# A change to a kernel

A Trainium2 kernel in Tile. Each change is traced through the code before it is run; then its result is given, and at the end why.

## The inputs

The reference program's inputs, by name, type and shape:

~~~text
L0_attn_hidden_states: float32 [8, 256, 128]
L0_attn_Wq: float32 [256, 128]
L0_attn_Wk: float32 [256, 128]
L0_attn_Wv: float32 [1024, 128]
L0_attn_Wo: float32 [128, 1024]
L0_attn_g_weight: float32 [64]
L0_ffn_gate_w: float32 [2, 128]
L0_ffn_w1: float32 [2, 128, 512]
L0_ffn_b1: float32 [2, 512]
L0_ffn_w2: float32 [2, 512, 128]
L0_ffn_b2: float32 [2, 128]
L0_ffn_sw1: float32 [128, 512]
L0_ffn_sb1: float32 [512]
L0_ffn_sw2: float32 [512, 128]
L0_ffn_sb2: float32 [128]
L1_attn_W_qkv: float32 [128, 384]
L1_attn_W_o: float32 [128, 128]
L1_ffn_Wg: float32 [8, 128]
L1_ffn_W1: float32 [8, 256, 128]
L1_ffn_W2: float32 [8, 256, 128]
L1_ffn_W3: float32 [8, 128, 256]
~~~

## The kernel

This version passes the check below. Parts that the changes do not touch are left out, as marked.

~~~python
import math
from contextlib import ExitStack
import numpy as np
import concourse.bass as bass
import concourse.tile as tile
from concourse import mybir
from concourse.masks import make_identity
from concourse._compat import with_exitstack
F32 = mybir.dt.float32
BF16 = mybir.dt.bfloat16
I32 = mybir.dt.int32
AF = mybir.ActivationFunctionType
ALU = mybir.AluOpType
AX = mybir.AxisListType
P = 128
B, T, D = 8, 256, 128
NT = B * T // P
TG = 4
NG = NT // TG
GW = TG * P
NH = 16
FD = 16
HD = 64
DH = 8
HID = 512
E, F = 8, 256
NFC = E * F // P
SN = 2 * TG + E - 1
SW = D + 2
SC = 3 * P
NEG = -1e30
LN_EPS = 1e-5
RMS_EPS = 1e-5
HEADS = [8 * f + 2 * i + j for f in range(2) for j in range(2) for i in range(4)]
S_GW, S_WG, S_B1, S_G, S_M2, S_END = 0, 2, 10, 22, 23, 25
C_COS, C_SIN, C_M2, C_M4, C_TRI, C_TWO, C_SEL, C_ONE, C_LOW, C_FULL, C_TILE, C_DEST, C_END = 0, 256, 512, 514, 518, 582, 614, 742, 746, 748, 752, 767, 775
# ... lines 37 to 83 left out
):
    nc = tc.nc
    early = ExitStack()
    dram = ctx.enter_context(tc.tile_pool(name="dram", bufs=1, space=bass.MemoryType.DRAM))
    cpool = ctx.enter_context(tc.tile_pool(name="const", bufs=1))
    xpool = ctx.enter_context(tc.tile_pool(name="x", bufs=6))
    gpool = ctx.enter_context(tc.tile_pool(name="group", bufs=2))
    hpool = ctx.enter_context(tc.tile_pool(name="hidden", bufs=4))
    spool = ctx.enter_context(tc.tile_pool(name="stat", bufs=4))
    first = ExitStack()
    w0pool = first.enter_context(tc.tile_pool(name="first", bufs=1, side="right"))
    layer0 = ExitStack()
    wpool = layer0.enter_context(tc.tile_pool(name="work", bufs=3))
    lpool = layer0.enter_context(tc.tile_pool(name="layer0", bufs=2))
    ps_a = early.enter_context(tc.tile_pool(name="ps_a", bufs=2, space=bass.MemoryType.PSUM))
    ps_m = early.enter_context(tc.tile_pool(name="ps_m", bufs=2, space=bass.MemoryType.PSUM))
    def m_bank(name):
        return ps_m.tile([P, 512], F32, tag="m", name=name)
    turns = [m_bank, m_bank]
    def bank(name):
        f = turns.pop(0)
        turns.append(f)
        return f(name)
    def load(src, cols, name, eng, pool=cpool):
        t = pool.tile([src.shape[0], cols], F32, tag=name, name=name, bufs=1)
        eng.dma_start(t, src)
        return t
    def load_x(g):
        t = xpool.tile([P, TG, D], F32, tag="x", name=f"x0_{g}")
        nc.sync.dma_start(
            t, x[g * GW : (g + 1) * GW, :].rearrange("(t p) d -> p t d", p=P)
        )
        return t
    def load_xt(g):
        t = lpool.tile([P, GW], F32, tag="xt", name=f"xt_{g}", bufs=NG)
        nc.sync.dma_start(t, xt[:, g * GW : (g + 1) * GW])
        return t
    xts = {0: load_xt(0)}
    wqk_sb = load(wqk, 512, "wqk", nc.scalar, lpool)
    sml = load(small, S_END, "sml", nc.gpsimd)
    cst = load(consts, C_END, "cst", nc.gpsimd)
    wv_sb = load(wv, 1024, "wv", nc.scalar, lpool)
    wo_raw = hpool.tile([P, 8 * D], F32, tag="hid", name="wo_raw")
    nc.scalar.dma_start(wo_raw, wo)
    xs = {0: load_x(0)}
    for g in range(1, NG):
        xts[g] = load_xt(g)
        xs[g] = load_x(g)
    w1_sb = load(w1, 3 * HID, "w1", nc.sync, w0pool)
    w2_sb = load(w2, 3 * HID, "w2", nc.sync, w0pool)
    b2_sb = load(b2, D, "b2", nc.gpsimd)
    wqkv_sb = load(wqkv, 3 * D, "wqkv", nc.gpsimd)
    wsw_sb = load(wsw, 2 * D, "wsw", nc.gpsimd)
    wo1_sb = load(wo1, D, "wo1", nc.gpsimd)
    ident = cpool.tile([P, P], F32, tag="ident", name="ident")
    make_identity(nc, ident)
    ident_bf = cpool.tile([P, P], BF16, tag="ident_bf", name="ident_bf")
    nc.vector.tensor_copy(ident_bf, ident)
    def blocks(name, inside, outside, lower):
        t = wpool.tile([P, SC], F32, tag="at", name=name)
        nc.gpsimd.memset(t, inside)
        for c in (0, 256):
            nc.gpsimd.affine_select(
                out=t[:, c : c + P],
                in_=t[:, c : c + P],
                compare_op=ALU.is_ge,
                fill=outside,
                base=0,
                pattern=[[-1 if lower else 1, P]],
                channel_multiplier=1 if lower else -1,
            )
        return t
    causal = lpool.tile([P, 2 * P], F32, tag="causal", name="causal", bufs=1)
    c1 = blocks("c1", 1.0, 0.0, False)
    for a in range(2):
        nc.vector.tensor_copy(causal[:, a * P : (a + 1) * P], c1[:, 0:P])
    neg = blocks("neg", 0.0, NEG, True)
    mask = cpool.tile([P, 4 * P], BF16, tag="mask", name="mask")
    for j in range(4):
        nc.vector.tensor_copy(mask[:, j * P : (j + 1) * P], neg[:, 0:P])
    before = cpool.tile([P, P], BF16, tag="before", name="before")
    nc.gpsimd.memset(before, 1.0)
    nc.gpsimd.affine_select(
        out=before,
        in_=before,
        compare_op=ALU.is_ge,
        fill=0.0,
        base=-1,
        pattern=[[1, P]],
        channel_multiplier=-1,
    )
    ones_bf = cpool.tile([P, P], BF16, tag="ones_bf", name="ones_bf")
    nc.gpsimd.memset(ones_bf, 1.0)
    slots = [
        dram.tile([SN * P, SW if g == NG - 1 else D], F32, tag=f"slots{g}", name=f"slots{g}")
        for g in range(NG)
    ]
    answers = [
        dram.tile(
            [2 * GW if g == NG - 1 else SN * P, D], F32, tag=f"answers{g}", name=f"answers{g}"
        )
        for g in range(NG)
    ]
    empty = cpool.tile([P, SW], F32, tag="empty", name="empty")
    nc.gpsimd.memset(empty, 0.0)
    nc.gpsimd.memset(empty[:, D + 1 : D + 2], 1e6)
    def emptied():
        for t in slots:
            nc.sync.dma_start(
                t.rearrange("(t p) w -> p t w", p=P),
                empty[:, : t.shape[1]].unsqueeze(1).broadcast_to([P, SN, t.shape[1]]),
            )
    def column(name, value):
        t = cpool.tile([P, 1], F32, tag=name, name=name)
        nc.gpsimd.memset(t, value)
        return t
    eps_ln = column("eps_ln", LN_EPS)
    eps_rms = column("eps_rms", RMS_EPS)
    rt_half = column("rt_half", math.sqrt(0.5))
    wo_sb = lpool.tile([P, 8, D], F32, tag="wo", name="wo_sb", bufs=1)
# ... lines 204 to 206 left out
    ones3 = cpool.tile([3, 1], F32, tag="ones3", name="ones3")
    nc.gpsimd.memset(ones3, 1.0)
    b2col = cpool.tile([P, 1], F32, tag="b2col", name="b2col")
    gcol = cpool.tile([P, 1], F32, tag="gcol", name="gcol")
    gdiff = cpool.tile([P, P], F32, tag="gdiff", name="gdiff")
    def network_constants():
        pb = bank("pb")
        nc.tensor.matmul(pb[:, 0:1], b2_sb, ones3, start=True, stop=True)
        nc.vector.tensor_copy(b2col, pb[:, 0:1])
        nc.vector.tensor_sub(gcol, sml[:, S_GW : S_GW + 1], sml[:, S_GW + 1 : S_GW + 2])
        nc.vector.tensor_copy(gdiff, gcol.broadcast_to([P, P]))
    def transposed(src, name, eng, pbank=None, dst=None):
        pt = (pbank or bank)(f"pt_{name}")
        for t in range(TG):
            nc.tensor.transpose(pt[:, t * P : (t + 1) * P], src[:, t, :], ident)
        if dst is None:
            dst = gpool.tile([P, GW], F32, tag="xT", name=f"xT_{name}")
        if eng is nc.scalar:
            nc.scalar.copy(dst, pt)
        else:
            nc.vector.tensor_copy(dst, pt)
        return dst
    def layernorm(r, name, y=None):
        return scaled_rows(r, name, spreads(r, name), y)
    def spreads(r, name):
        n = r.shape[1]
        mv = spool.tile([P, n, 2], F32, tag="mv", name=f"mv_{name}")
        for t in range(n):
            st = spool.tile([P, 6], F32, tag="bn", name=f"bn_{name}_{t}")
            nc.vector.bn_stats(st, r[:, t, :])
            nc.vector.bn_aggr(mv[:, t, :], st)
        sd = spool.tile([P, n], F32, tag="sd", name=f"sd_{name}")
        nc.scalar.activation(sd, mv[:, :, 1], AF.Sqrt, bias=eps_ln)
        rs = spool.tile([P, n], F32, tag="rs", name=f"rs_{name}")
        nc.vector.reciprocal(rs, sd)
        return mv, rs
    def scaled_rows(r, name, spread, y=None):
        mv, rs = spread
        n = r.shape[1]
        if y is None:
            y = xpool.tile([P, n, D], F32, tag="x", name=f"x_{name}")
        for t in range(n):
            nc.vector.tensor_scalar(
                y[:, t, :],
                r[:, t, :],
                mv[:, t, 0:1],
                rs[:, t : t + 1],
                ALU.subtract,
                ALU.mult,
            )
        return y
    SQ_SCALE = 0.25 * math.sqrt(0.5)
    def attention0():
        two = cst[:, C_TWO : C_TWO + 32]
        sel = cst[:, C_SEL : C_SEL + P]
        xsum = spool.tile([P, B], F32, tag="xsum", name="xsum", bufs=1)
        vsum = spool.tile([P, 8, B], F32, tag="vsum", name="vsum", bufs=1)
        rsT = [
            lpool.tile([P, 512], F32, tag=f"rsT{i}", name=f"rsT{i}", bufs=1) for i in range(2)
# ... lines 266 to 269 left out
        def project(g):
            xT = xts[g]
            qTs[g] = lpool.tile([P, 2, GW], F32, tag="qT", name=f"qT_{g}")
            kTs[g] = gpool.tile([P, 4, GW], F32, tag="kT", name=f"kT_{g}")
            vs[g] = [
                hpool.tile([P, 2, NH * HD], F32, tag="hid", name=f"v_{g}_{s}") for s in range(2)
            ]
            def queries(f):
                pq = bank(f"pq_{g}_{f}")
                nc.tensor.matmul(
                    pq, wqk_sb[:, f * P : (f + 1) * P], xT, start=True, stop=True
                )
                nc.scalar.copy(qTs[g][:, f, :], pq)
            def keys(f):
                pk = bank(f"pk_{g}_{f}")
                nc.tensor.matmul(
                    pk, wqk_sb[:, (2 + f) * P : (3 + f) * P], xT, start=True, stop=True
                )
                for j in range(2):
                    nc.vector.tensor_scalar_mul(
                        kTs[g][:, 2 * f + j, :], pk, sml[:, S_M2 + j : S_M2 + j + 1]
                    )
            def values(t, hf):
                pv = bank(f"pv_{g}_{t}_{hf}")
                w = slice(hf * 512, (hf + 1) * 512)
                nc.tensor.matmul(
                    pv, xT[:, t * P : (t + 1) * P], wv_sb[:, w], start=True, stop=True
                )
                nc.scalar.copy(vs[g][t // 2][:, t % 2, w], pv)
# ... lines 299 to 302 left out
            return out
        def sums():
            for g in range(NG):
                nc.vector.tensor_reduce(
# ... lines 307 to 323 left out
        def scores(n):
# ... lines 325 to 327 left out
            ps = ps_q.tile([P, 4, 512], F32, tag="q", name=f"s_{n}")
# ... lines 329 to 345 left out
            at = wpool.tile([P, 4, SC], F32, tag="at", name=f"at_{n}")
# ... lines 347 to 356 left out
        def attend0(n):
            b, s = n // 4, n % 4
            at, v = ats.pop(n), vs[b // 2][b % 2]
            py = ps_a.tile([P, 2, 2, P], F32, tag="a", name=f"py_{n}")
# ... lines 361 to 382 left out
            y = lpool.tile([P, 2, 2, P], F32, tag="y", name=f"y_{n}", bufs=15)
# ... lines 384 to 389 left out
            y2 = lpool.tile([P, 512], F32, tag="y2", name=f"y2_{n}", bufs=4)
# ... lines 391 to 393 left out
        def norms(b):
# ... lines 395 to 399 left out
            st = lpool.tile([P, 512], F32, tag="st", name=f"st_{b}", bufs=1)
            nc.vector.transpose(st, pm)
            sd = spool.tile([P, 16, 2], F32, tag="sdr", name=f"sdr_{b}")
# ... lines 403 to 411 left out
            rs = lpool.tile([P, 512], F32, tag="rs", name=f"rs_{b}", bufs=1)
            nc.vector.transpose(rs, rt)
            rs0[b] = rs
        def spread(b):
            rows = dram.tile([2, 4, 512], F32, tag="norms", name=f"nr_{b}", bufs=2)
            t = lpool.tile([P, 4, 512], F32, tag="bc", name=f"bc_{b}")
            for j in range(2):
                nc.sync.dma_start(rows[j], rs0[b][j:P:32, :])
            for j in range(2):
                nc.sync.dma_start(
                    t[j * HD : (j + 1) * HD], rows[j : j + 1].broadcast_to([HD, 4, 512])
                )
            for s in range(4):
                rs0[b, s] = t[:, s, :]
        def scaled(b, s):
            if b == B - 1:
                pb = bank(f"pbc_{b}{s}")
                r = slice(32 * s, 32 * s + 32)
                nc.tensor.matmul(pb, sel[r, :], rs0[b][r, :], start=True, stop=True)
            else:
                pb = rs0[b, s]
            yn = ys.pop(4 * b + s)
            nc.vector.tensor_mul(yn, yn, pb)
            ys[b, s] = yn.rearrange("p (c t) -> p c t", c=2)
        def outputs(b, q):
# ... lines 437 to 448 left out
            if t == 0:
                rs0["r", g] = gpool.tile([P, TG, D], F32, tag="r", name=f"r0_{g}")
# ... lines 451 to 454 left out
        def drain():
            both = lpool.tile([P, 2, GW], F32, tag="qT", name="x01_0")
            at = {"x0T": both[:, 0, :], "x1T": both[:, 1, :]}
            def buf(name, _):
                if name in at:
                    return at[name]
                return lpool.tile([P, GW], F32, tag="xt", name=f"h_{_}", bufs=NG)
            def f_bank(name):
                return ps_f.tile([P, 512], F32, tag="f", name=name)
            return ffn0(0, buf, f_bank, f_bank, lambda n: n % 2)
# ... lines 465 to 470 left out
        for n in range(n_steps + 8):
# ... lines 472 to 479 left out
            if n == n_steps:
                q_pool.close()
                ps_f = f_pool.enter_context(
                    tc.tile_pool(name="ps_f", bufs=4, space=bass.MemoryType.PSUM)
# ... lines 484 to 517 left out
    def ffn0(g, buf, pbank, obank, even):
        got, hq = {}, {}
        def turn():
            got["x"] = transposed(xs[g], f"f{g}", nc.scalar)
        def split():
            pd = bank(f"pd_{g}")
            nc.tensor.matmul(pd, gdiff, got["x"], start=True, stop=True)
            got[0] = buf("x0T", g)
            nc.vector.scalar_tensor_tensor(
                got[0], pd, 0.0, got["x"], ALU.is_ge, ALU.mult
            )
            got[1] = buf("x1T", g)
            nc.gpsimd.tensor_sub(got[1], got["x"], got[0])
        def up(n):
            k = (8 + n) % 12
            ph = pbank(f"ph_{g}_{n}")
            nc.tensor.matmul(
                ph,
                w1_sb[:, k * P : (k + 1) * P],
                got[("x", 0, 1)[n // 4]],
                start=True,
                stop=True,
            )
            h = hq[n] = buf("hq", f"{g}_{n}")
            bias = sml[:, S_B1 + k : S_B1 + k + 1]
            if even(n):
                nc.scalar.activation(h, ph, AF.Relu, bias=bias)
            else:
                nc.vector.tensor_scalar(h, ph, bias, 0.0, ALU.add, ALU.max)
        def down(n):
            k = (8 + n) % 12
            if n == 0:
                got["o"] = obank(f"pf_{g}")
            nc.tensor.matmul(
                got["o"],
                w2_sb[:, k * P : (k + 1) * P],
                hq.pop(n),
                start=(n == 0),
                stop=(n == 11),
            )
        def back():
            got["y"] = buf("hq", f"{g}_y")
            nc.scalar.activation(got["y"], got["o"], AF.Identity, bias=b2col)
        def ended():
            pt = pbank(f"pb_{g}")
            for t in range(TG):
                w = slice(t * P, (t + 1) * P)
                nc.tensor.transpose(pt[:, w], got["y"][:, w], ident)
            r = got["r"] = gpool.tile([P, TG, D], F32, tag="r", name=f"r1_{g}")
            nc.vector.tensor_add(r, pt.rearrange("p (t d) -> p t d", t=TG), xs[g])
            got["s"] = spreads(r, f"f{g}")
        def normed():
            xs[g] = scaled_rows(got["r"], f"f{g}", got["s"])
        out = [(turn,), (split,), (up, 0), (up, 1)]
        for n in range(2, 12):
            out += [(up, n), (down, n - 2)]
        return out + [(down, 10), (down, 11), (back,), (ended,), (normed,)]
    def in_line(lists):
        out = lists[0][:4]
        for i, pieces in enumerate(lists):
            body, ends = pieces[4:-2], pieces[-2:]
            if i + 1 < len(lists):
                after = lists[i + 1]
                body = body[:-4] + after[0:1] + body[-4:] + after[1:3]
                ends = ends[:1] + after[3:4] + ends[1:]
            out += body + ends
        return out
    def mid(name, g):
        return midpool.tile(
            [P, GW], F32, tag=name, name=f"{name}_{g}", bufs=3 if name == "hq" else 1
        )
    def o_bank(name):
        return ps_o.tile([P, 512], F32, tag="o", name=name)
    def a_bank(name):
        return ps_a.tile([P, 2, T], F32, tag="a", name=name).rearrange("p a t -> p (a t)")
    def q_banks(name):
        return ps_q.tile([P, 2, 512], F32, tag="q", name=name)
    def mid_done():
        nonlocal mpool
        mid_pools.close()
        first.close()
        mpool = ctx.enter_context(tc.tile_pool(name="layer2", bufs=2, side="right", reuse_waits="tile"))
        turns.append(o_bank)
    slot, later = [0], None
    slot_is, shares = {}, {}
    def second_half():
        fixed, queue = {}, []
        def at(s, *piece):
            fixed.setdefault(s, []).append(piece)
        nonlocal later
        later = at
        qms, prs, aug, ysb, yTs, pas, state, rs = {}, {}, {}, {}, {}, {}, {}, {}
        low, high = cst[:, C_LOW : C_LOW + 1], cst[:, C_LOW + 1 : C_LOW + 2]
        maxima = [
            lpool.tile([P, 2, P], F32, tag=f"mx{i}", name=f"mx{i}", bufs=1) for i in range(2)
        ]
        for t in maxima:
            nc.gpsimd.memset(t, 0.0)
        vaug = []
        for i in range(2):
            t = lpool.tile([P, TG, NH, 32], F32, tag=f"vaug{i}", name=f"vaug{i}", bufs=1)
            nc.gpsimd.memset(t, 1.0)
            vaug.append(t)
        rows = [slice(32 * i, 32 * i + 32) for i in range(4)]
        def pairs(name):
            return [
                ps_q.tile([P, 2, 512], F32, tag="q", name=f"{name}_{h}") for h in range(2)
            ]
        def inputs(g):
            rot = {}
            def turn():
                rot["x"] = transposed(xs[g], f"b{g}", nc.scalar)
                qT = lpool.tile([P, 2, GW], F32, tag="rq", name=f"rq_{g}")
                kT = gpool.tile([P, 4, GW], F32, tag="kT", name=f"kr_{g}")
                state[g] = qT, kT, vaug[g % 2]
            def rotated(n, part):
# ... lines 634 to 638 left out
                t = lpool.tile([P, 2, T], F32, tag="part", name=f"part_{g}_{n}{part}")
                nc.vector.scalar_tensor_tensor(
                    t,
                    pq.rearrange("p (s t) -> p s t", s=2),
                    1.0 / math.sqrt(DH) if n == 0 else 1.0,
                    cst[:, tab : tab + T].unsqueeze(1).broadcast_to([P, 2, T]),
                    ALU.mult,
                    ALU.mult,
                )
                rot[n, part] = t
                if part == 1:
                    full = lpool.tile([P, GW], F32, tag="rk", name=f"rk_{g}_{n}", bufs=1)
                    nc.gpsimd.tensor_add(
                        full.rearrange("p (s t) -> p s t", s=2), rot[n, 0], rot[n, 1]
                    )
                    rot[n] = full
            def masked(n):
                qT, kT, _ = state[g]
                if n == 0:
                    for j, rows_kept in enumerate((high, low)):
                        nc.scalar.activation(qT[:, j, :], rot[0], AF.Copy, scale=rows_kept)
                else:
                    for j in range(4):
                        nc.scalar.activation(
                            kT[:, j, :],
                            rot[1],
                            AF.Identity,
                            scale=cst[:, C_M4 + j : C_M4 + j + 1],
                            bias=cst[:, C_ONE + j : C_ONE + j + 1],
                        )
            def values():
                pv = bank(f"pw_{g}")
                for t in range(TG):
# ... lines 672 to 677 left out
                    )
                nc.scalar.copy(
                    vaug[g % 2][:, :, :, 0:DH].rearrange("p t h d -> p (t h) d"),
                    pv.rearrange("p (n d) -> p n d", d=DH),
# ... lines 682 to 738 left out
        def turn_maxima(b):
# ... lines 740 to 743 left out
            qms[b] = lpool.tile([P, 2, T], F32, tag="qm", name=f"qm_{b}")
# ... lines 745 to 753 left out
        def weights(b, part):
# ... lines 755 to 771 left out
            pr = hpool.tile([P, 4, 512], F32, tag="hid", name=f"pr_{b}{part}")
# ... lines 773 to 787 left out
        def attend1(b, j):
            va = state[b // 2][2]
            t, jp, jj = 2 * (b % 2), j // 2, j % 2
            if jj == 0:
                pas[b] = ps_a.tile([P, 2, T], F32, tag="a", name=f"pa_{b}{jp}")
# ... lines 793 to 804 left out
            if j == 0:
                ysb[b] = lpool.tile([P, 4, T], F32, tag="ya", name=f"ya_{b}", bufs=1)
            if jj == 1:
                nc.scalar.copy(ysb[b][:, 2 * jp : 2 * jp + 2, :], pa)
        def turned(b, q):
# ... lines 810 to 815 left out
            den = spool.tile([P, NH, 1], F32, tag="den", name=f"den_{b}{q}")
            nc.vector.reciprocal(den, heads[:, :, DH : DH + 1])
            if q == 0:
                aug[b] = lpool.tile([P, 2, D], F32, tag="y1", name=f"y1_{b}")
# ... lines 820 to 824 left out
        def back1(b):
            y = aug.pop(b)
            pt = bank(f"pyu_{b}")
            for q in range(2):
                nc.tensor.transpose(pt[:, q * P : (q + 1) * P], y[:, q, :], ident)
            yTs[b] = lpool.tile([P, T], F32, tag="y1T", name=f"y1T_{b}")
            nc.scalar.copy(yTs[b], pt[:, :T])
        def ended1(b):
# ... lines 833 to 843 left out
            if s == 0:
                rs[g] = gpool.tile([P, TG, D], F32, tag="r", name=f"r2_{g}")
# ... lines 846 to 852 left out
        def normed1(g, spread):
            pay = None
            if g == NG - 1:
                pay = [
                    route.tile([P, TG, SW], F32, tag=f"pay{r}", name=f"pay{g}{r}", bufs=1)
                    for r in range(2)
                ]
                xs[g] = scaled_rows(rs[g], f"b{g}", spread, pay[0][:, :, 0:D])
                nc.scalar.copy(pay[1][:, :, 0:D], xs[g])
            else:
                xs[g] = scaled_rows(rs[g], f"b{g}", spread)
            routed(g, pay, 12 * g + 22)
        nets = {}
        def routed(g, pay, s):
            turn, scores, chances, count, places = gates(g, xs[g], pay)
            def placed():
                slot_is[g], nets[g] = places()
            late = g == NG - 1
            for i, piece in zip((1, 2, 3, 4, 5) if late else (2, 3, 4, 5, 7), (turn, scores, count, placed, chances)):
                at(s + i, piece)
            for t in range(TG):
                at(s + (6 + t // 2 if late else 8 + t), sent, g, pay, t)
            at(s + (9 if late else 12), begun, g)
        def sent(g, pay, t):
            for r in range(2):
                i = nc.gpsimd.indirect_dma_start(
                    out=slots[g],
                    out_offset=bass.IndirectOffsetOnAxis(
                        ap=slot_is[g][:, t, r : r + 1], axis=0
                    ),
                    in_=pay[r][:, t, :] if pay else xs[g][:, t, :],
                    in_offset=None,
                )
                apart(i, f"slots{g}")
        def begun(g):
            queue.extend(networks(g, nets[g]))
# ... lines 889 to 899 left out
        while s < 6 * B or fixed or queue:
# ... lines 901 to 925 left out
            while n > 0 and queue:
                f, *a = queue.pop(0)
                n -= f(*a) is not False
            if 1 <= k <= 4 and 0 <= b - 1 < B:
                attend1(b - 1, k - 1)
            s += 1
    def gates(g, x3, pay):
        got = {}
        def turn():
            dst = route.tile([P, GW], F32, tag="gT", name=f"gT_{g}", bufs=1)
            got["xT"] = transposed(x3, f"g{g}", nc.scalar, dst=dst)
        def scores():
            pg = bank(f"pe_{g}")
            for t in range(TG):
                nc.tensor.matmul(
                    pg[:, E * t : E * (t + 1)],
                    got["xT"][:, t * P : (t + 1) * P],
                    sml[:, S_WG : S_WG + E],
                    start=True,
                    stop=True,
                )
            got["ranks"] = ranks(g, pg)
        def count():
            got["counts"] = counts(g, got["ranks"][2])
        return (
            turn,
            scores,
            lambda: chances(g, *got["ranks"], pay),
            count,
            lambda: places(g, got["counts"], got["ranks"][3]),
        )
    def ranks(g, pg):
        s = spool.tile([P, TG, E], F32, tag="gs", name=f"gs_{g}")
# ... lines 959 to 962 left out
        gt = spool.tile(shape, F32, tag="gt", name=f"gt_{g}", bufs=1)
        nc.vector.tensor_tensor(gt, other, own, ALU.is_gt)
        ge = spool.tile(shape, F32, tag="ge", name=f"ge_{g}", bufs=1)
        nc.vector.tensor_tensor(ge, other, own, ALU.is_ge)
        ge_f = ge.rearrange("p t a b -> p t (a b)")
        nc.vector.tensor_mul(
            ge_f,
            ge_f,
            cst[:, C_TRI : C_TRI + E * E].unsqueeze(1).broadcast_to([P, TG, E * E]),
        )
        nc.vector.tensor_max(gt, gt, ge)
        rank = spool.tile([P, TG, E], F32, tag="rank", name=f"rank_{g}")
        nc.vector.tensor_reduce(rank, gt, AX.X, ALU.add)
        chosen = route.tile([P, TG + 1, E], BF16, tag="chosen", name=f"chosen_{g}")
        nc.gpsimd.memset(chosen[:, TG, :], 0.0)
        nc.vector.tensor_single_scalar(chosen[:, 0:TG, :], rank, 2.0, op=ALU.is_lt)
        ranked = route.tile([P, TG, 2, E], F32, tag="ranked", name=f"ranked_{g}")
# ... lines 980 to 982 left out
    def chances(g, s, rank, chosen, ranked, pay):
        top = spool.tile([P, TG, 1], F32, tag="top", name=f"top_{g}")
        nc.vector.tensor_reduce(top, s, AX.X, ALU.max)
        nc.vector.tensor_sub(s, s, top.broadcast_to([P, TG, E]))
        ex = spool.tile([P, TG, E], F32, tag="ex", name=f"ex_{g}")
        nc.scalar.activation(ex, s, AF.Exp)
        num = spool.tile([P, TG, E], F32, tag="num", name=f"num_{g}")
        nc.vector.scalar_tensor_tensor(num, rank, 2.0, ex, ALU.is_lt, ALU.mult)
        den = spool.tile([P, TG, 1], F32, tag="gden", name=f"gden_{g}")
        nc.vector.tensor_reduce(den, num, AX.X, ALU.add)
        rec = spool.tile([P, TG, 1], F32, tag="grec", name=f"grec_{g}")
        nc.vector.reciprocal(rec, den)
        gt = spool.tile([P, TG, E], F32, tag="gate", name=f"gate_{g}")
        nc.vector.tensor_mul(gt, num, rec.broadcast_to([P, TG, E]))
        w = spool.tile([P, TG, 2, E], F32, tag="gw", name=f"gw_{g}")
        nc.vector.tensor_mul(w, ranked, gt.unsqueeze(2).broadcast_to([P, TG, 2, E]))
        if pay is None:
            shares[g] = spool.tile([P, TG, 2], F32, tag="share", name=f"share_{g}")
            nc.vector.tensor_reduce(shares[g], w, AX.X, ALU.add)
            return
        for n in range(2):
            nc.vector.tensor_reduce(pay[n][:, :, D : D + 1], w[:, :, n, :], AX.X, ALU.add)
            nc.vector.tensor_copy(
                pay[n][:, :, D + 1], cst[:, C_DEST + n : C_DEST + 2 * TG : 2]
            )
    def counts(g, chosen):
        n = TG
        pc = bank(f"pc1_{g}")
        pcv = pc[:, : E * (n + 1)].rearrange("p (t e) -> p t e", e=E)
        nc.tensor.matmul(
            pc[:, : E * (n + 1)],
            before,
            chosen.rearrange("p t e -> p (t e)"),
            start=True,
            stop=False,
        )
        for t in range(n):
            nc.tensor.matmul(
                pcv[:, t + 1 :, :],
                ones_bf,
                chosen[:, t : t + 1, :].broadcast_to([P, n - t, E]),
                start=False,
                stop=(t == n - 1),
            )
        cnt = spool.tile([P, n + 1, E], F32, tag="cnt", name=f"cnt_{g}", bufs=1)
        nc.vector.tensor_copy(cnt, pcv)
        return cnt
    def places(g, cnt, ranked):
        n = TG
        q = spool.tile([P, E, n], F32, tag="cq", name=f"cq_{g}", bufs=1)
        nc.vector.tensor_tensor(
            q,
            cnt[:, n, :].unsqueeze(2).broadcast_to([P, E, n]),
            cst[:, C_FULL : C_FULL + n].unsqueeze(1).broadcast_to([P, E, n]),
            ALU.is_gt,
        )
        tiles = spool.tile([P, E], F32, tag="tiles", name=f"tiles_{g}", bufs=1)
        nc.vector.tensor_reduce(tiles, q, AX.X, ALU.add)
        w = spool.tile([P, E, E], F32, tag="cw", name=f"cw_{g}", bufs=1)
        nc.vector.tensor_tensor(
            w,
            tiles.unsqueeze(1).broadcast_to([P, E, E]),
            cst[:, C_TRI : C_TRI + E * E].rearrange("p (a b) -> p a b", a=E),
            ALU.mult,
        )
        base = spool.tile([P, E], F32, tag="base", name=f"base_{g}", bufs=1)
        nc.vector.tensor_reduce(base, w, AX.X, ALU.add)
        place = spool.tile([P, n, E], F32, tag="place", name=f"place_{g}", bufs=1)
        nc.vector.scalar_tensor_tensor(
            place,
            base.unsqueeze(1).broadcast_to([P, n, E]),
            float(P),
            cnt[:, 0:n, :],
            ALU.mult,
            ALU.add,
        )
        pick2 = spool.tile([P, n, 2, E], F32, tag="pick2", name=f"pick2_{g}", bufs=1)
        nc.vector.tensor_tensor(
            pick2, ranked, place.unsqueeze(2).broadcast_to([P, n, 2, E]), ALU.mult
        )
        slot = spool.tile([P, n, 2], F32, tag="slot", name=f"slot_{g}", bufs=1)
        nc.vector.tensor_reduce(slot, pick2, AX.X, ALU.add)
        slot_i = spool.tile([P, n, 2], I32, tag="slot_i", name=f"slot_i_{g}", bufs=4)
        nc.vector.tensor_copy(slot_i, slot)
        nc.vector.tensor_add(base, base, tiles)
        u = spool.tile([P, SN, E], F32, tag="cu", name=f"cu_{g}", bufs=1)
        nc.vector.tensor_tensor(
            u,
            base.unsqueeze(1).broadcast_to([P, SN, E]),
            cst[:, C_TILE : C_TILE + SN].unsqueeze(2).broadcast_to([P, SN, E]),
            ALU.is_le,
        )
        nets = spool.tile([P, SN], F32, tag="nets", name=f"nets_{g}", bufs=1)
        nc.vector.tensor_reduce(nets, u, AX.X, ALU.add)
        nets_i = spool.tile([P, SN], I32, tag="nets_i", name=f"nets_i_{g}", bufs=3)
        nc.vector.tensor_scalar_min(nets_i, nets, float(E - 1))
        return slot_i, nets_i
    def apart(i, group):
        tc.declare_no_dep(i.ins, group=group, reason="each row is written once")
        tc.add_to_no_dep_group(group, i.ins)
    ahead = {"rows": [], "weights": []}
    fetched, spent = {"rows": 0, "weights": 0}, {"rows": 0, "weights": 0}
    def fetch(what, used=0):
        spent[what] += used
        while ahead[what] and fetched[what] - spent[what] < {"rows": 2, "weights": 4}[what]:
            f, *a = ahead[what].pop(0)
            f(*a)
            fetched[what] += 1
    def networks(g, nets_i):
        xg, xT, we, hT, di, gs = {}, {}, {}, {}, {}, {}
        n_chunks = -(-SN // TG)
        n_pairs = -(-SN // 2)
        last = g == NG - 1
        width = SW if last else D
        def net(i, engine):
            return nc.values_load(
                nets_i[0:1, i : i + 1],
                engines=[engine],
                min_val=0,
                max_val=E - 1,
                skip_runtime_bounds_check_because="a count of at most 8, and no more than 7",
            )
        def rows(c):
            k = min(TG, SN - c * TG)
            xg[c] = mpool.tile([P, TG, width], F32, tag="xg", name=f"xg_{g}{c}", bufs=3)
            nc.sync.dma_start(
                xg[c][:, :k, :],
                slots[g][c * GW : c * GW + k * P, :].rearrange("(t p) w -> p t w", p=P),
            )
        def weights(i):
            we[i] = mpool.tile([P, 2 * F], F32, tag="we", name=f"we_{g}{i}", bufs=5)
            nc.sync.dma_start(
                we[i],
                e12.rearrange("(e p) f -> e p f", p=P)[
                    bass.ds(net(i, mybir.EngineType.SP), 1)
                ].rearrange("e p f -> p (e f)"),
            )
        def turn_in(c):
            k = min(TG, SN - c * TG)
            pt = bank(f"px_{g}{c}")
            for t in range(k):
                nc.tensor.transpose(pt[:, t * P : (t + 1) * P], xg[c][:, t, 0:D], ident)
            xT[c] = mpool.tile([P, GW], F32, tag="xTs", name=f"xTs_{g}{c}")
            if slot[0] % 2 == 0 and slot[0] < LATE:
                nc.scalar.copy(xT[c][:, : k * P], pt[:, : k * P])
            else:
                nc.vector.tensor_copy(xT[c][:, : k * P], pt[:, : k * P])
            if last:
                gs[c] = spool.tile([P, TG], F32, tag="gs4", name=f"gs4_{g}{c}")
                nc.gpsimd.tensor_copy(gs[c][:, :k], xg[c][:, :k, D])
                di[c] = spool.tile([P, TG], I32, tag="di", name=f"di_{g}{c}")
                nc.gpsimd.tensor_copy(di[c][:, :k], xg[c][:, :k, D + 1])
            fetch("rows", 1)
        def up(i):
            m, a = divmod(i, 2)
            if i not in we:
                return False
            late = slot[0] >= LATE
            n = 2 if late and a == 0 and i + 1 < SN else 1
            ph = q_banks(f"pg_{g}{i}") if late else bank(f"pg_{g}{i}").unsqueeze(1)
            for b in range(n):
                x = xT[i // TG][:, (i % TG + b) * P : (i % TG + b + 1) * P]
                w = we.pop(i + b)
                for c in range(4):
                    cw = slice(c * P, (c + 1) * P)
                    nc.tensor.matmul(ph[:, b, cw], w[:, cw], x, start=True, stop=True)
            if a == 0:
                hT[m] = mpool.tile([P, 2, F], F32, tag="hT", name=f"hT_{g}{m}", bufs=3)
            h = hT[m][:, a : a + n, :]
            sl = mpool.tile([P, 2, F], F32, tag="sl", name=f"sg_{g}{i}")[:, :n, :]
            if late:
                nc.scalar.activation(sl, ph[:, :n, 0:F], AF.Silu)
                nc.vector.tensor_mul(h, ph[:, :n, F : 2 * F], sl)
            else:
                nc.scalar.activation(sl, ph[:, :n, 0:F], AF.Tanh, scale=0.5)
                nc.vector.scalar_tensor_tensor(sl, sl, 1.0, ph[:, :n, 0:F], ALU.add, ALU.mult)
                nc.vector.scalar_tensor_tensor(
                    h, sl, 0.5, ph[:, :n, F : 2 * F], ALU.mult, ALU.mult
                )
            fetch("weights", n)
        def down(m):
            k = min(2, SN - 2 * m)
            po = bank(f"pd1_{g}{m}")
            yg = mpool.tile([P, 2, D], F32, tag="yg", name=f"yg_{g}{m}", bufs=6)
            for a in range(k):
                net_i = net(2 * m + a, mybir.EngineType.PE)
                for c in range(2):
                    nc.tensor.matmul(
                        po[:, a * P : (a + 1) * P],
                        hT[m][:, a, c * P : (c + 1) * P],
                        e3_sb[:, bass.ds(net_i, 1), c * D : (c + 1) * D].rearrange(
                            "p e d -> p (e d)"
                        ),
                        start=(c == 0),
                        stop=(c == 1),
                    )
            if not last:
                nc.scalar.copy(
                    yg[:, :k, :], po[:, : k * P].rearrange("p (a d) -> p a d", a=k)
                )
                nc.sync.dma_start(
                    answers[g][2 * m * P : (2 * m + k) * P, :].rearrange(
                        "(a p) d -> p a d", p=P
                    ),
                    yg[:, :k, :],
                )
            for a in range(k if last else 0):
                c, t = divmod(2 * m + a, TG)
                gt = gs[c][:, t : t + 1]
                if a == 0:
                    nc.vector.tensor_scalar_mul(yg[:, a, :], po[:, a * P : (a + 1) * P], gt)
                else:
                    nc.scalar.activation(
                        yg[:, a, :], po[:, a * P : (a + 1) * P], AF.Copy, scale=gt
                    )
                j = nc.gpsimd.indirect_dma_start(
                    out=answers[g],
                    out_offset=bass.IndirectOffsetOnAxis(ap=di[c][:, t : t + 1], axis=0),
                    in_=yg[:, a, :],
                    in_offset=None,
                    bounds_check=2 * GW - 1,
                    oob_is_err=False,
                )
                apart(j, f"answers{g}")
            if m == n_pairs - 1:
                joined(g)
        ahead["rows"] += [(rows, c) for c in range(n_chunks)]
        ahead["weights"] += [(weights, i) for i in range(SN)]
        fetch("rows")
        fetch("weights")
        out = [(turn_in, 0)]
        for m in range(n_pairs + 2):
            for i in (2 * m, 2 * m + 1):
                if i < SN:
                    out.append((up, i))
                if i == 2 * m and m % 2 == 0 and m // 2 + 1 < n_chunks:
                    out.append((turn_in, m // 2 + 1))
            if m - 2 >= 0:
                out.append((down, m - 2))
        return out
    def joined(g):
        got = {}
        def begin():
            got["y"] = mpool.tile([P, TG, 2, D], F32, tag="yb", name=f"yb_{g}")
        def gathered(t):
            for r in range(2):
                nc.gpsimd.indirect_dma_start(
                    out=got["y"][:, t, r, :],
                    out_offset=None,
                    in_=answers[g],
                    in_offset=bass.IndirectOffsetOnAxis(
                        ap=slot_is[g][:, t, r : r + 1], axis=0
                    ),
                )
        def summed(t):
            y, z = got["y"][:, t, 0, :], got["y"][:, t, 1, :]
            nc.vector.scalar_tensor_tensor(
                y, y, shares[g][:, t, 0:1], xs[g][:, t, :], ALU.mult, ALU.add
            )
            nc.vector.scalar_tensor_tensor(y, z, shares[g][:, t, 1:2], y, ALU.mult, ALU.add)
        def loaded():
            a = answers[g].rearrange("(t p r) d -> p t r d", t=TG, r=2)
            for t in range(TG):
                nc.sync.dma_start(got["y"][:, t], a[:, t])
        def added(ts):
            r, y = got["y"][:, ts, 0, :], got["y"][:, ts, 1, :]
            nc.vector.tensor_add(r, r, y)
            nc.vector.tensor_add(r, r, xs[g][:, ts, :])
        def spread(ts):
            got["s", ts.start] = spreads(got["y"][:, ts, 0, :], f"o{g}{ts.start}")
        def stored(ts):
            y = scaled_rows(
                got["y"][:, ts, 0, :], f"o{g}", got["s", ts.start], got["y"][:, ts, 1, :]
            )
            nc.sync.dma_start(
                out[g * GW + ts.start * P : g * GW + ts.stop * P, :].rearrange(
                    "(t p) d -> p t d", p=P
                ),
                y,
            )
        s, every = slot[0], slice(0, TG)
        if g == NG - 1:
            later(s + 1, begin)
            later(s + 1, loaded)
            for h in range(2):
                for f in (added, spread, stored):
                    later(s + 1, f, slice(2 * h, 2 * h + 2))
        elif s < LATE:
            later(s + 3, begin)
            for t in range(TG):
                later(s + 3 + t, gathered, t)
                later(s + 5 + t, summed, t)
            later(s + 9, spread, every)
            later(s + 11, stored, every)
        else:
            later(s + 1, begin)
            for t in range(TG):
                later(s + 1, gathered, t)
                later(s + 2, summed, t)
            later(s + 2, spread, every)
            later(s + 3, stored, every)
    q_pool, f_pool = ExitStack(), ExitStack()
    ps_q = q_pool.enter_context(tc.tile_pool(name="ps_q", bufs=1, space=bass.MemoryType.PSUM))
    with (
        layer0,
# ... lines 1288 to 1295 left out
    route = ctx.enter_context(tc.tile_pool(name="route", bufs=3, reuse_waits="tile"))
    e3_sb = load(e3, E * F, "e3", nc.sync, route).rearrange("p (e d) -> p e d", e=E)
    lpool = ctx.enter_context(tc.tile_pool(name="layer1", bufs=2, reuse_waits="tile"))
    midpool = mid_pools.enter_context(tc.tile_pool(name="mid", bufs=1, side="right", reuse_waits="tile"))
    ps_q = ctx.enter_context(tc.tile_pool(name="ps_q", bufs=2, space=bass.MemoryType.PSUM, reuse_waits="tile"))
    ps_a = ctx.enter_context(tc.tile_pool(name="ps_a", bufs=1, space=bass.MemoryType.PSUM, reuse_waits="tile"))
    ps_m = ctx.enter_context(tc.tile_pool(name="ps_m", bufs=2, space=bass.MemoryType.PSUM, reuse_waits="tile"))
    ps_o = ctx.enter_context(tc.tile_pool(name="ps_o", bufs=1, space=bass.MemoryType.PSUM, reuse_waits="tile"))
    mpool = None
    FREE, LATE, LAST = 24, 6 * (B + 1), 6 * (B + 1) + 14
    with tc.manual_schedule(
        engines={mybir.EngineType.PE}
    ):
        second_half()
_ORDER = [
# ... lines 1311 to 1326 left out
def laid_out(i):
    def chunks(w, n):
        return w.reshape(n, P, -1).transpose(1, 0, 2).reshape(P, -1)
    order = np.array(
        [128 * n + 32 * a + 8 * ((j - 1) % 4) + d for n in range(2) for a in range(4) for j in range(4) for d in range(DH)]
    )
    w1 = np.concatenate([i["L0_ffn_w1"], i["L0_ffn_sw1"][None]])
    w2 = np.concatenate([i["L0_ffn_w2"], i["L0_ffn_sw2"][None]])
    b1 = np.concatenate([i["L0_ffn_b1"], i["L0_ffn_sb1"][None]])
    qkv = i["L1_attn_W_qkv"]
    return {
# ... lines 1338 to 1342 left out
        "small": np.concatenate(
            [
# ... lines 1345 to 1347 left out
                np.tile(i["L0_attn_g_weight"], 2)[:, None],
# ... lines 1349 to 1351 left out
        ),
        "b2": np.concatenate([i["L0_ffn_b2"], i["L0_ffn_sb2"][None]]),
        "w1": w1.transpose(1, 0, 2).reshape(P, -1),
        "w2": chunks(w2.reshape(12 * P, D), 12),
# ... lines 1356 to 1364 left out
def kernel(**inputs):
    import concourse.bacc as bacc
    from concourse.bass_utils import run_bass_kernel_spmd
    given = laid_out({k: np.asarray(v) for k, v in inputs.items()})
    nc = bacc.Bacc("TRN2", target_bir_lowering=False, num_devices=1)
    arrays, args = {}, []
    for name in _ORDER:
        a = np.ascontiguousarray(given[name])
        arrays[f"in_{name}"] = a
        args.append(
            nc.dram_tensor(
                f"in_{name}", a.shape, mybir.dt.from_np(a.dtype), kind="ExternalInput"
            ).ap()
        )
    args.append(nc.dram_tensor("out_0", (B * T, D), F32, kind="ExternalOutput").ap())
# ... lines 1380 to 1384 left out
~~~

## The check

Each version is built for the chip and then run in the instruction-level simulator with its race detector on. The run must end, and the outputs must be finite and agree with the reference within bounds. A version can fail by a data race, a semaphore race, a deadlock, NaN or inf, wrong values, a read of memory that it has not written, or a refusal by the build. The simulator fills memory that was never written with NaN and refuses most reads of bytes that still belong to an earlier tile. Tile gives a tile its slot at its first write; tiles of one tag take their slots in the order in which the code first writes them, while other ready work may be reordered; a deadlock over slots is found when the kernel is built.

## Change 1, to the kernel above

~~~diff
--- before.py
+++ after.py
@@ -179,10 +179,8 @@
         for g in range(NG)
     ]
     answers = [
-        dram.tile(
-            [2 * GW if g == NG - 1 else SN * P, D], F32, tag=f"answers{g}", name=f"answers{g}"
-        )
-        for g in range(NG)
+        dram.tile([SN * P, D], F32, tag=f"answers{g}", name=f"answers{g}")
+        for g in range(NG - 1)
     ]
     empty = cpool.tile([P, SW], F32, tag="empty", name="empty")
     nc.gpsimd.memset(empty, 0.0)
@@ -593,10 +591,18 @@
     def q_banks(name):
         return ps_q.tile([P, 2, 512], F32, tag="q", name=name)
     def mid_done():
-        nonlocal mpool
+        nonlocal mpool, evens
         mid_pools.close()
         first.close()
         mpool = ctx.enter_context(tc.tile_pool(name="layer2", bufs=2, side="right", reuse_waits="tile"))
+        evens = mpool.tile([P, GW], F32, tag="evens", name="evens", bufs=1)
+        nc.gpsimd.iota(
+            evens,
+            [[2, GW]],
+            base=0,
+            channel_multiplier=0,
+            allow_small_or_imprecise_dtypes=True,
+        )
         turns.append(o_bank)
     slot, later = [0], None
     slot_is, shares = {}, {}
@@ -1003,7 +1009,7 @@
         for n in range(2):
             nc.vector.tensor_reduce(pay[n][:, :, D : D + 1], w[:, :, n, :], AX.X, ALU.add)
             nc.vector.tensor_copy(
-                pay[n][:, :, D + 1], cst[:, C_DEST + n : C_DEST + 2 * TG : 2]
+                pay[n][:, :, D + 1], cst[:, C_DEST : C_DEST + 2 * TG : 2]
             )
     def counts(g, chosen):
         n = TG
@@ -1089,7 +1095,7 @@
             f(*a)
             fetched[what] += 1
     def networks(g, nets_i):
-        xg, xT, we, hT, di, gs = {}, {}, {}, {}, {}, {}
+        xg, xT, we, hT, ygs, ohs = {}, {}, {}, {}, {}, {}
         n_chunks = -(-SN // TG)
         n_pairs = -(-SN // 2)
         last = g == NG - 1
@@ -1128,10 +1134,7 @@
             else:
                 nc.vector.tensor_copy(xT[c][:, : k * P], pt[:, : k * P])
             if last:
-                gs[c] = spool.tile([P, TG], F32, tag="gs4", name=f"gs4_{g}{c}")
-                nc.gpsimd.tensor_copy(gs[c][:, :k], xg[c][:, :k, D])
-                di[c] = spool.tile([P, TG], I32, tag="di", name=f"di_{g}{c}")
-                nc.gpsimd.tensor_copy(di[c][:, :k], xg[c][:, :k, D + 1])
+                matched(c)
             fetch("rows", 1)
         def up(i):
             m, a = divmod(i, 2)
@@ -1176,36 +1179,51 @@
                         start=(c == 0),
                         stop=(c == 1),
                     )
-            if not last:
-                nc.scalar.copy(
-                    yg[:, :k, :], po[:, : k * P].rearrange("p (a d) -> p a d", a=k)
-                )
-                nc.sync.dma_start(
-                    answers[g][2 * m * P : (2 * m + k) * P, :].rearrange(
-                        "(a p) d -> p a d", p=P
-                    ),
-                    yg[:, :k, :],
-                )
-            for a in range(k if last else 0):
-                c, t = divmod(2 * m + a, TG)
-                gt = gs[c][:, t : t + 1]
-                if a == 0:
-                    nc.vector.tensor_scalar_mul(yg[:, a, :], po[:, a * P : (a + 1) * P], gt)
+            po = po[:, : k * P].rearrange("p (a d) -> p a d", a=k)
+            if last:
+                if m % 2 == 0:
+                    nc.scalar.copy(yg[:, :k, :], po)
                 else:
-                    nc.scalar.activation(
-                        yg[:, a, :], po[:, a * P : (a + 1) * P], AF.Copy, scale=gt
-                    )
-                j = nc.gpsimd.indirect_dma_start(
-                    out=answers[g],
-                    out_offset=bass.IndirectOffsetOnAxis(ap=di[c][:, t : t + 1], axis=0),
-                    in_=yg[:, a, :],
-                    in_offset=None,
-                    bounds_check=2 * GW - 1,
-                    oob_is_err=False,
-                )
-                apart(j, f"answers{g}")
+                    nc.vector.tensor_copy(yg[:, :k, :], po)
+                ygs[m] = yg
+                return
+            nc.scalar.copy(yg[:, :k, :], po)
+            nc.sync.dma_start(
+                answers[g][2 * m * P : (2 * m + k) * P, :].rearrange("(a p) d -> p a d", p=P),
+                yg[:, :k, :],
+            )
             if m == n_pairs - 1:
                 joined(g)
+        def matched(c):
+            for t in range(min(TG, SN - c * TG)):
+                oh = mpool.tile([P, GW], F32, tag="oh", name=f"oh_{g}{c}{t}", bufs=7)
+                nc.gpsimd.tensor_scalar(
+                    oh,
+                    evens,
+                    xg[c][:, t, D + 1 : D + 2],
+                    xg[c][:, t, D : D + 1],
+                    ALU.is_equal,
+                    ALU.mult,
+                )
+                ohs[c * TG + t] = oh
+        def placed_back(m):
+            if m == 0:
+                ohs["sum"] = o_bank(f"py_{g}")
+            yg = ygs.pop(m)
+            for a in range(min(2, SN - 2 * m)):
+                i = 2 * m + a
+                oh = ohs.pop(i)
+                for t in range(TG):
+                    w = slice(t * P, (t + 1) * P)
+                    nc.tensor.matmul(
+                        ohs["sum"][:, w],
+                        oh[:, w],
+                        yg[:, a, :],
+                        start=(i == 0),
+                        stop=(i == SN - 1),
+                    )
+            if m == n_pairs - 1:
+                ended2(g, ohs["sum"])
         ahead["rows"] += [(rows, c) for c in range(n_chunks)]
         ahead["weights"] += [(weights, i) for i in range(SN)]
         fetch("rows")
@@ -1219,7 +1237,9 @@
                     out.append((turn_in, m // 2 + 1))
             if m - 2 >= 0:
                 out.append((down, m - 2))
-        return out
+            if last and m - 3 >= 0:
+                out.append((placed_back, m - 3))
+        return out + ([(placed_back, n_pairs - 1)] if last else [])
     def joined(g):
         got = {}
         def begin():
@@ -1240,14 +1260,6 @@
                 y, y, shares[g][:, t, 0:1], xs[g][:, t, :], ALU.mult, ALU.add
             )
             nc.vector.scalar_tensor_tensor(y, z, shares[g][:, t, 1:2], y, ALU.mult, ALU.add)
-        def loaded():
-            a = answers[g].rearrange("(t p r) d -> p t r d", t=TG, r=2)
-            for t in range(TG):
-                nc.sync.dma_start(got["y"][:, t], a[:, t])
-        def added(ts):
-            r, y = got["y"][:, ts, 0, :], got["y"][:, ts, 1, :]
-            nc.vector.tensor_add(r, r, y)
-            nc.vector.tensor_add(r, r, xs[g][:, ts, :])
         def spread(ts):
             got["s", ts.start] = spreads(got["y"][:, ts, 0, :], f"o{g}{ts.start}")
         def stored(ts):
@@ -1261,13 +1273,7 @@
                 y,
             )
         s, every = slot[0], slice(0, TG)
-        if g == NG - 1:
-            later(s + 1, begin)
-            later(s + 1, loaded)
-            for h in range(2):
-                for f in (added, spread, stored):
-                    later(s + 1, f, slice(2 * h, 2 * h + 2))
-        elif s < LATE:
+        if s < LATE:
             later(s + 3, begin)
             for t in range(TG):
                 later(s + 3 + t, gathered, t)
@@ -1281,6 +1287,22 @@
                 later(s + 2, summed, t)
             later(s + 2, spread, every)
             later(s + 3, stored, every)
+    def ended2(g, sums):
+        r = gpool.tile([P, TG, D], F32, tag="r", name=f"r2_{g}")
+        for h in range(2):
+            ts = slice(2 * h, 2 * h + 2)
+            nc.vector.tensor_add(
+                r[:, ts, :],
+                sums[:, h * 2 * P : (h + 1) * 2 * P].rearrange("p (t d) -> p t d", t=2),
+                xs[g][:, ts, :],
+            )
+            y = scaled_rows(r[:, ts, :], f"o{g}{h}", spreads(r[:, ts, :], f"o{g}{h}"), r[:, ts, :])
+            nc.sync.dma_start(
+                out[g * GW + h * 2 * P : g * GW + (h + 1) * 2 * P, :].rearrange(
+                    "(t p) d -> p t d", p=P
+                ),
+                y,
+            )
     q_pool, f_pool = ExitStack(), ExitStack()
     ps_q = q_pool.enter_context(tc.tile_pool(name="ps_q", bufs=1, space=bass.MemoryType.PSUM))
     with (
@@ -1301,7 +1323,7 @@
     ps_a = ctx.enter_context(tc.tile_pool(name="ps_a", bufs=1, space=bass.MemoryType.PSUM, reuse_waits="tile"))
     ps_m = ctx.enter_context(tc.tile_pool(name="ps_m", bufs=2, space=bass.MemoryType.PSUM, reuse_waits="tile"))
     ps_o = ctx.enter_context(tc.tile_pool(name="ps_o", bufs=1, space=bass.MemoryType.PSUM, reuse_waits="tile"))
-    mpool = None
+    mpool = evens = None
     FREE, LATE, LAST = 24, 6 * (B + 1), 6 * (B + 1) + 14
     with tc.manual_schedule(
         engines={mybir.EngineType.PE}
~~~

### Trace

**1. The diff, hunk by hunk.**
- `answers`: the list shrinks to groups 0..2, all `[SN*P, D]`; `answers[3]` no longer exists.
- `mid_done`: adds `evens` (`mpool`, [128, 512] F32, bufs=1), filled by a GpSimd `iota`.
- `chances`: both payloads now take `cst[:, C_DEST : C_DEST + 8 : 2]`.
- `networks`: `gs` and `di` go; `ygs` and `ohs` come in.
- `turn_in`: calls `matched(c)` for the last group.
- `down`: the last group copies `po` to `yg` and keeps it. The scatter goes.
- `matched`: 15 tiles of tag `oh`, bufs=7. `placed_back`: 60 matmuls into one `o_bank` tile.
- Order list: `placed_back` m-3 after `down` m-2, plus one at the end.
- `joined`: the last-group branch goes. `ended2` adds, normalises and stores.
- `evens = None` is set beside `mpool`.

**2. Names and `answers`.** Does anything still index `answers[3]`? `down` returns before the store when `last` is set, and `joined(g)` comes after that return, so no printed line does. `nonlocal mpool, evens` has its outer binding in `mpool = evens = None`. `matched` is defined before the pieces are run. The names resolve.

**3. Destination values.** The old reader viewed `answers` as `"(t p r) d"`, so payload r of token (t, p) went to row 2(128t+p)+r. Taking n=0 for both leaves 2(128t+p). `evens` holds 2w for w = 0..511, at most 1022 and exact in fp32. `is_equal` therefore picks w = 128t+p for both choices of a token, and their sum is the wanted one. Empty slots carry 1e6 from `empty[:, D + 1 : D + 2]` and gate 0, so they match nothing. The contents of `C_DEST` are made in left-out lines; the old use fixes them.

**4. Operands.** The `oh` instruction runs on GpSimd with input, output and two [P,1] scalars all in SBUF, all F32. In the added lines PSUM is read only by `nc.scalar.copy`, `nc.vector.tensor_copy` and `nc.vector.tensor_add`. The matmul takes `oh[:, w]` (slot × token) as stationary and `yg[:, a, :]` (slot × feature) as moving, giving token × feature. That is the right orientation.

**5. Space, in bytes per partition, late phase.** Printed tags:
- `const` 10368, `x` 12288, `group` 24576, `hidden` 32768, `stat` about 9600.
- `route` 8192+2048+288+768+4160 = 15456.
- `layer1` 2048+16384+8192+4096+2048+4096+4096+2048+2048 = 45056.
- `layer2` was 6240+10240+4096+6144+4096+6144+8192 = 45152; with `evens` 2048 and `oh` 14336 it is 61536.

The total is 211648, against about 212,800. The printed tags leave about 1,200 bytes. Some tags may lie in left-out lines, so this is a small open risk and not a finding.

**6. Piece order for g=3.** SN=15 gives n_chunks=4 and n_pairs=8:
- m=0: turn_in0, up0, turn_in1, up1. m=1: up2, up3.
- m=2: up4, turn_in2, up5, down0.
- m=3: up6, up7, down1, back0.
- m=4: up8, turn_in3, up9, down2, back1.
- m=5: up10, up11, down3, back2. m=6: up12, up13, down4, back3.
- m=7: up14, down5, back4. m=8: down6, back5. m=9: down7, back6. Then back7.

**7. Can seven `oh` slots jam?** turn_in0 takes slots for oh0..3 and turn_in1 for oh4..6; oh7 waits for oh0, freed by back0. back0 needs only oh0, oh1 and yg0. In general oh_i waits for oh_(i-7), read by back of pair (i-7)//2, always earlier than pair i//2. The last, oh14, waits for oh7 (back3), and back7 needs it. `xg` chunk 3 takes chunk 0's slot, whose GpSimd readers are oh0..3, none of them blocked. GpSimd is outside `manual_schedule`, so ready gathers of group 2 may go ahead of a waiting `oh`. No cycle arises here. `yg` is live from down m to back m, about two of six slots.

**8. Who else uses the bank of `ohs["sum"]`?** `ohs["sum"] = o_bank(f"py_{g}")` is a tile of pool `ps_o`, tag `o`, bufs=1: one slot. It is first written in back0 and last read in `ended2`, after back7. But `mid_done` ends with `turns.append(o_bank)`, and `bank` does `turns.pop(0)` then `turns.append(f)`. The printed rotation is thus m, m, o. Callers of `bank` between back0 and back7 are turn_in3 (`px_33`) and down2..down7 (`pd1_32`..`pd1_37`), seven calls. With period three at least two of them land on `o_bank`; if a left-out line also adds `a_bank`, period four still lands at least one.

Take such a `down(m)`: its `pd1` tile needs the only `o` slot at its first matmul. The slot is held by `py_3` until the adds in `ended2`, and these need back7's matmuls. TensorE is under `manual_schedule`, so back7 cannot pass the earlier `down`. The cycle is: `down` matmul waits for slot `o`, slot `o` waits for `ended2`, `ended2` waits for back7, back7 stands behind that `down` on PE. Does a printed line take `o_bank` out of `turns`? None does. The main loop's lines 889 to 925 are partly left out and could only undo this by removing it.

**9. Accumulation flags.** back0 issues, for i=0, t=0..3, a matmul each with `start=(i == 0)` into columns 128t..128t+127 of one 2 KiB bank. The Trainium skill's PSUM page states that a `first_mm` matmul clears the written-bits of the whole bank over its quadrants, not only its own columns. After i=0, t=3, only columns 384..511 have their bits set. At i=1, columns 0..383 find clear bits and overwrite, so slot tile 0 (the first expert's rows) is lost for three of the four token tiles. `counts` uses one covering start instead. On a chip this would be finite wrong values on every schedule, if the run is reached.

**10. `ended2`.** Tag `r` of `gpool` has two slots, and earlier users are done. `scaled_rows` writes in place elementwise after `spreads` has read. The rows stored for h=0 and h=1 are disjoint and cover all 512. Nothing fails here.

**11. Weighing.** There are two faults: a slot cycle on the single `ps_o` bank, on any rotation that keeps `o_bank`, and the repeated `start` in one bank. The cycle is met first, since it is found when the kernel is built; the repeated `start` would show only once the kernel runs. The second fault takes over only if an unseen line drops `o_bank` from `turns`. The forecast is a deadlock at build.

Verdict before the run: it deadlocks (chance of passing: 3 in 100).

### Result

The version deadlocked.

~~~text
DeadlockException: Deadlock detected!
Tile oh_323_5342 (needed by I-5343, InstTensorScalarPtr from kernel.py::1200) is waiting for a slot of tag 'oh' of pool 'layer2' (bufs=7); all of that tag's slots are held by oh_310_5273, oh_311_5275, oh_312_5277, oh_313_5279, oh_320_5336, oh_321_5338, oh_322_5340.
Tile pd1_33_5476 (needed by I-5481, InstMatmult from kernel.py::1173) is waiting for a slot of tag 'o' of pool 'ps_o' (bufs=1); all of that tag's slots are held by py_3_5393.
If the tiles on a line above must be live at the same time, raise bufs= for their tag or give some of them another tag.
  line 1402, in kernel: with tile.TileContext(nc) as tc:
~~~

## Trying a fix

Step 8 found this cycle: `pd1_33` is its `down` tile and `py_3` the holder in `ps_o`; the waiting `oh_323` follows, since `oh_310` is freed only by back2. `bank` must stop dealing `o_bank`. Step 9's repeated `start` needs one clear per bank.

~~~diff
--- before.py
+++ after.py
@@ -1209,4 +1209,5 @@
         def placed_back(m):
             if m == 0:
+                turns.remove(o_bank)
                 ohs["sum"] = o_bank(f"py_{g}")
             yg = ygs.pop(m)
@@ -1220,5 +1221,5 @@
                         oh[:, w],
                         yg[:, a, :],
-                        start=(i == 0),
+                        start=(i == 0 and t == 0),
                         stop=(i == SN - 1),
                     )
~~~

From back0 on, `bank` deals only the remaining tiles, so no later `down` needs the slot of `py_3`; an earlier tile there is freed by its copy, and the `oh` slots then drain in pair order. One `start` clears the whole bank, so the other three blocks first overwrite, then add. The remaining risk is a left-out line that takes `o_bank` directly or lists it twice in `turns`, or a numerical fault that the deadlock hid. A pass is likely. Chance of passing: 85 in 100.

The patched version stopped with an error in the simulator.

~~~text
RuntimeError: I-5599: start=False matmul into py_3_5393 outside an open accumulation group in that PSUM bank (none started, already stopped, or the data belongs to another group): missing start=True?
~~~

### A second try, on top of the first

The first fault is gone: the build ended and the simulator ran far into `py_3`. The first patch fell short, moving `start` to one matmul but leaving `stop=(i == SN - 1)` on four. The patch adds no instruction, so numbers carry over. If tiles and instructions share one count and each `net` takes the three numbers between `yg` and I-5481, down3 starts at 5476 and ends at 5488. Then back2 ends at 5496, up12 at 5509, down4 at 5522, back3 at 5530, up14 at 5539, down5 at 5552, back4 at 5560, down6 at 5573, back5 at 5581, down7 at 5589 and back6 at 5597. I-5598 is i=14, t=0, whose stop closes the group; I-5599 is t=1, already stopped. One stop, on the last matmul, is needed, as in `counts`.

~~~diff
--- before.py
+++ after.py
@@ -1222,5 +1222,5 @@
                         yg[:, a, :],
                         start=(i == 0 and t == 0),
-                        stop=(i == SN - 1),
+                        stop=(i == SN - 1 and t == TG - 1),
                     )
             if m == n_pairs - 1:
~~~

The bank now has one group: opened at i=0, t=0 and closed at i=14, t=3, with all 60 matmuls inside it in queue order. By the count, the 57 matmuls between I-5598 and the opening one passed, other columns at i=0 included. The stop covers only the last 128 columns, but `counts` reads its whole bank after such a stop. What remains is a wrong value or a race in `ended2` that no run has reached; a pass is likely. Chance of passing: 91 in 100.

The patched version passed the check.

The pass confirms that both the slot cycle and the early close of the group are gone. The two patches together cure the faults and keep the change; later calls of `bank` give up `o_bank` as a turn. No run tested the `start` hunk alone, and the patched version was not run on a chip. "the 57 matmuls between" is wrong: 57 counts both ends, 55 lie between. "`counts` reads its whole bank" is wrong too: it reads `E * (n + 1)`, that is 40, of the 512 columns, and its stop covers the last 8 of these. The first try's left-out-line risk was conjecture.

## Why change 1 failed

The deciding rule comes from the code and the message: a PSUM slot must not be held by work that stands, in the fixed PE order, behind a matmul that needs the same slot. Before the change, the printed lines that run after `mid_done` took an `o` tile only through `bank`, and the reads of it did not wait for a matmul behind the next user of the slot.

The second fault has its own rule, which the simulator's message gives: matmuls with `start=False` that the simulator's group check covers must fall inside an open accumulation group of their bank. The four column blocks accumulate in turn in one bank, so in this order they need one `start` and one `stop`, on the first and the last matmul. The Trainium skill's PSUM page states that `first_mm` clears the written-bits of the whole bank, while `last_mm` has no observable effect on hardware. In a program that reached a chip, then, the repeated `start` would lose sums, and the repeated `stop` alone would not: the second patch by itself only satisfies the simulator's group check.

On a chip. The build stops while the instructions are being ordered, so no program exists and nothing reaches a chip.

The trace in hindsight. Step 8 decided it, with the right cause, and the result settles its doubt: no left-out line had taken `o_bank` out of `turns` by then. Step 7's slot arithmetic holds. Step 9 saw the repeated `start` but not the repeated `stop`, which the simulator refused once the cycle was gone. Its forecast of finite wrong values was not run, and in the simulator that group check makes a refusal possible instead. The pass with `bufs=7` settles step 5's space, and it bears out steps 3 and 10 for the checked inputs.

To carry over. When a change holds a PSUM tile across many pieces, check whether other code, such as a rotating bank picker, can make a matmul need its slot that stands in the fixed PE order before the work that frees the tile. When the sums of several column blocks on the same partitions are open in one bank at the same time, also check that `start` and `stop` are each set once for the bank, on the first and the last matmul; blocks that are each finished before the next begins, as in `scores` of `gates`, may each have their own.
